# A change to a kernel

A Trainium2 kernel in raw Bass. Each change is traced through the code before it is run; then its result is given, and at the end why.

## The inputs

From the reference program:

~~~python
kernel_name = 'mk_decoder_preln_d2_seqx_r8_7fca3c'
~~~

The reference program's inputs, by name, type and shape:

~~~text
x: float32 [4, 256, 128]
ctx_1024: float32 [4, 256, 128]
mask_BxS2_ik0: int32 [4, 256]
L0_attn_wq: float32 [128, 128]
L0_attn_wk: float32 [128, 128]
L0_attn_wv: float32 [128, 128]
L0_xattn_Wq: float32 [128, 128]
L0_xattn_Wk: float32 [128, 128]
L0_xattn_Wv: float32 [128, 128]
L0_xattn_Wo: float32 [128, 128]
L0_xattn_W_bias: float32 [256, 256]
L0_ffn_w_gate: float32 [8, 128]
L0_ffn_w_in: float32 [8, 512, 128]
L0_ffn_w_out: float32 [8, 128, 512]
L1_attn_Wq: float32 [128, 128]
L1_attn_bq: float32 [128]
L1_attn_Wk: float32 [128, 128]
L1_attn_bk: float32 [128]
L1_attn_Wv: float32 [128, 128]
L1_attn_bv: float32 [128]
L1_attn_Wo: float32 [128, 128]
L1_attn_bo: float32 [128]
L1_xattn_WQ: float32 [128, 128]
L1_xattn_WK: float32 [128, 128]
L1_xattn_WV: float32 [128, 128]
L1_xattn_WO: float32 [128, 128]
L1_ffn_Wg: float32 [4, 128, 4]
L1_ffn_bg: float32 [4, 4]
L1_ffn_W1: float32 [4, 128, 512]
L1_ffn_b1: float32 [4, 512]
L1_ffn_W2: float32 [4, 512, 128]
L1_ffn_b2: float32 [4, 128]
~~~

## The kernel

This version passes the check below. Parts that the changes do not touch are left out, as marked.

~~~python
import concourse.bass as bass
from concourse import mybir
from contextlib import ExitStack
B, T, D = 4, 256, 128
H, DH = 16, 8
P = 128
NT = B * T // P
TPB = T // P
HALF = B * T // 2
HPG = 4
G = H // HPG
QUAD = P // HPG
MAXROW = 3 * DH
E0, F0 = 8, 512
# ... lines 15 to 20 stand in the diff
        self.engine, self.semaphore, self.base, self.n = engine, semaphore, 0, 0
    def mark(self, instruction):
        instruction.then_inc(self.semaphore, 1)
        self.n += 1
    def wait(self):
        self.engine.wait_ge(self.semaphore, self.base + self.n)
    def step(self, instruction):
        self.mark(instruction)
        self.wait()
    def loop(self, i, per):
        self.outer, self.per = self.base + self.n, per
        self.base, self.n = i * per + self.outer, 0
    def end(self, count):
        assert self.n == self.per, self.n
        self.base, self.n = self.outer + count * self.per, 0
def decoder_kernel(nc, w, out):
    f32, f32r, bf16 = mybir.dt.float32, mybir.dt.float32r, mybir.dt.bfloat16
    ALU, ACT, AX = mybir.AluOpType, mybir.ActivationFunctionType, mybir.AxisListType
    ds = bass.ds
    ctx = ExitStack()
    with ctx:
        def sb(name, shape, dt=f32):
            return ctx.enter_context(nc.sbuf_tensor(name, shape, dt))
        def sem(name):
            return ctx.enter_context(nc.semaphore(name))
        x = sb("x", [P, NT, D])
        ident = sb("ident", [P, P])
# ... lines 48 to 52 left out
        first_row = sb("first_row", [P, P])
        diag = sb("diag", [P, P])
        diag_h = sb("diag_h", [P, H])
        tie0 = sb("tie0", [P, E0, E0])
        tie1 = sb("tie1", [P, E1, E1])
        wgate0 = sb("wgate0", [P, E0])
        wi0 = sb("wi0", [P, E0, F0 // P, D])
        wo0 = sb("wo0", [P, E0, F0 // P, D])
# ... lines 61 to 70 left out
        selr = sb("selr", [P, 2, G, 2, P], f32r)
        mean_w = sb("mean_w", [P, P])
        halfs = sb("halfs", [P, NT])
        v1_tok = sb("v1_tok", [P, NT, D])
        k1hi = sb("k1hi", [P, B * T], f32r)
        k1lo = sb("k1lo", [P, B * T], f32r)
        maskf = sb("maskf", [P, NT])
        early = ExitStack()
        def sb_early(name, shape, dt=f32):
            return early.enter_context(nc.sbuf_tensor(name, shape, dt))
        rope = sb_early("rope", [P, 2, T])
        w0 = sb_early("w0", [P, 5, D])
        ctxT = sb_early("ctxT", [P, B * T])
        wctx = sb_early("wctx", [P, 4, D])
# ... lines 85 to 93 stand in the diff
        w2hi = sb("w2hi", [P, E1, FC, D], f32r)
        w2lo = sb("w2lo", [P, E1, FC, D], f32r)
        cwT = sb("cwT", [P, 2, HALF], f32r)
        sel_er = sb("sel_er", [P, E1, P], f32r)
# ... lines 98 to 102 left out
        xnT = sb("xnT", [P, B * T])
        big = sb("big", [P, 8192])
        bigr = sb("bigr", [P, 8192], f32r)
        ps = ctx.enter_context(nc.psum_tensor("ps", [P, 8, 512], f32))
# ... lines 107 to 116 stand in the diff
        km = bigr[:, 4096:8192].rearrange("p (h t) -> p h t", h=H)
        vaug = sb("vaug", [P, TPB, H, QUAD])
        nmax = sb("nmax", [P, TPB, G, P])
        prob = big[:, 0:4096].rearrange("p (s n) -> p s n", s=8)
# ... lines 121 to 159 left out
        oNT = sb("oNT", [P, TPB, P])
        rs = sb("rs", [P, TPB, H])
        S = {}
        def s(name):
            if name not in S:
                S[name] = sem(name)
            return S[name]
        LAYERS = ("at0", "xa0", "ff0", "at1", "xa1", "ff1")
        def ln(L, each):
            return each * LAYERS.index(L)
        block = ctx.enter_context(nc.Block())
        def wait(engine, semaphore, value):
            if not isinstance(value, int) or value > 0:
                engine.wait_ge(semaphore, value)
# ... lines 174 to 185 left out
        def pipelined(slot, beside={}, early={}):
# ... lines 187 to 198 left out
        def _(sp):
            def load(name, dst, src):
                sp.dma_start(dst, src).then_inc(s("ld_" + name), 16)
            load("x", x[:, :, :], w["x"].rearrange("(n p) d -> p n d", p=P))
            load("w0", w0[:, :, :], w["w0"])
# ... lines 204 to 213 stand in the diff
            load("at1", bo1[:, :], w["bo1"].partition_broadcast(P))
            load("at1", sincos[:, :, :], w["sincos"])
            load("at1", diag[:, :], w["diag"])
            load("at1", diag_h[:, :], w["diag_h"])
# ... lines 218 to 220 left out
            load("xa1", mask_i[:, :], w["mask"])
            load("ff1", wg1[:, :, :], w["wg1"])
            load("ff1", bg1[:, :, :], w["bg1"].partition_broadcast(P))
            load("ff1", b1[:, :, :], w["b1"])
# ... lines 225 to 233 stand in the diff
                        sp.wait_ge(s(L + "_stkev"), g + 1)
                    else:
                        sp.wait_ge(s(L + "_kev"), 2 * (b - 1) + g // 2 + 1)
                        sp.wait_ge(s(L + "_s"), H * (b - 1) + HPG * g + HPG)
                    for j in range(HPG):
# ... lines 239 to 246 stand in the diff
            padded_keys("xa1")
            rows = out.rearrange("(n p) d -> p n d", p=P)
            for hf in range(2):
                n = slice(4 * hf, 4 * hf + 4)
                sp.wait_ge(s("final"), hf + 1)
                sp.dma_start(rows[:, n, :], x[:, n, :]).then_inc(s("stored"), 16)
            sp.wait_ge(s("stored"), 32)
        @block.gpsimd
        def _(pool):
            own = OwnOrder(pool, s("pool_own"))
            pool.sem_inc(s("ff1_pad"), 2)
            pool.memset(halfs[:, :], -0.5).then_inc(s("const"), 1)
            pool.memset(mean_w[:, :], 1.0 / T).then_inc(s("const"), 1)
            pool.memset(nmax[:, :, :, :], 0.0).then_inc(s("const"), 1)
            pool.memset(vaug[:, :, :, :], 0.0).then_inc(s("const"), 1)
            pool.memset(km[:, :, :].bitcast(f32), 0.0).then_inc(s("const"), 1)
# ... lines 263 to 273 stand in the diff
                own.step(pool.tensor_scalar(vare[:, n], mv[:, n, 1], LN_EPS, None, ALU.add))
                pool.tensor_tensor(rstd[:, n], vare[:, n], halfs[:, n], ALU.pow).then_inc(s("ln_rstd"), 1)
            def head_values(L, vals, b, g):
                pool.wait_ge(s(L + "_pv"), G * b + g + 1)
                pool.tensor_copy(vaug[:, :, HPG * g:HPG * g + HPG, 0:DH],
                                 vals[:, ds(TPB * b, TPB), HPG * DH * g:HPG * DH * (g + 1)]
# ... lines 280 to 304 stand in the diff
                pool.wait_ge(s("xa0_dne"), 2 * hf + 2)
                pool.tensor_tensor(ratio[:, c], ratio[:, c], weights[:, c], ALU.mult).then_inc(s("xa0_rat"), 1)
            for hf in range(2):
                rstds("xa0", hf)
# ... lines 309 to 354 left out
            def round_(r):
                for u in range(2 * E1):
# ... lines 357 to 360 left out
                    pool.tensor_tensor(cur[:, c], cur[:, c], yw[:, u % 2, :], ALU.add).then_inc(s("ff1_pad"), 1)
# ... lines 362 to 364 left out
        def _(act):
            for L in ("at0", "xa1"):
                act.sem_inc(s(L + "_exp"), 2)
# ... lines 368 to 387 stand in the diff
                    act.activation(qk[:, g, :, :], ps[:, FIRST_BANKS[g], :].rearrange("p (a t) -> p a t", a=2),
                                   ACT.Identity, bias=one_row[:, :]).then_inc(s(L + "_stkev"), 1)
            def evacuate_queries(L, b, g):
                act.wait_ge(s(L + "_qst"), G * (b - 1) + g + 1)
                act.activation(qk[:, g, 0, :], ps[:, 6, 0:T], ACT.Identity, bias=one_row[:, :]
                               ).then_inc(s(L + "_qev"), 1)
            def evacuate_keys(L, b, gg):
                act.wait_ge(s(L + "_kst"), 2 * (b - 1) + gg + 1)
                for g in (2 * gg, 2 * gg + 1):
# ... lines 397 to 422 stand in the diff
                act.activation(weights[:, c], ps[:, 2 * hf, :], ACT.Copy).then_inc(s("xa0_dne"), 1)
                act.wait_ge(s("xa0_dn"), 2 * hf + 2)
                act.activation(ratio[:, c], ps[:, 2 * hf + 1, :], ACT.Copy, scale=0.5).then_inc(s("xa0_dne"), 1)
            def attention(L, causal, early={}):
                def slot(k, b):
                    if queries := stacked(QUERIES_OUT, k, b):
                        evacuate_queries(L, *queries)
                    if keys := stacked(KEYS_OUT, k, b):
# ... lines 431 to 436 stand in the diff
                        if h % HPG == 0:
                            act.wait_ge(s(L + "_pv"), G + G * bb + h // HPG - 1)
                        c = slice(P if causal else 0, TPB * T)
                        act.activation(prob[:, h % 8, c], ps[:, 2 + h % 2, c], ACT.Exp, scale=DH ** -0.5
                                       ).then_inc(s(L + "_exp"), 1)
                    if k in (1, 9) and b >= 1:
                        gg = k // 8
                        act.wait_ge(s(L + "_pv"), G + G * (b - 1) + 2 * gg + 2)
                        act.activation(oT[:, 2 * gg:2 * gg + 2, :], ps[:, 4, :].rearrange("p (g t) -> p g t", g=2),
                                       ACT.Copy).then_inc(s(L + "_oT"), 1)
                    if causal and k == 14 and b >= 1:
                        act.wait_ge(s(L + "_onT"), b)
# ... lines 449 to 455 stand in the diff
                act.wait_ge(s("xa0_q"), hf + 1)
                act.activation(gate_q[:, hf * HALF:hf * HALF + HALF], ps[:, 4 + hf, :], ACT.Tanh, scale=0.5
                               ).then_inc(s("xa0_th"), 1)
            for k in range(2):
                act.wait_ge(s("we_pe"), 4 * (k + 1))
                act.activation(we0[:, 4 * k:4 * k + 4, :], ps[:, 4 + k, :].rearrange("p (e d) -> p e d", d=D),
                               ACT.Copy).then_inc(s("we_ev"), 1)
            for hf in range(2):
                evacuate_xnT("ff0", hf)
            for hf in range(2):
                act.wait_ge(s("ctx_k1"), hf + 1)
                act.activation(k1hi[:, hf * HALF:hf * HALF + HALF], ps[:, 6 + hf, :], ACT.Copy).then_inc(s("ctx_hi"), 1)
# ... lines 468 to 470 left out
            def rounded_weights(experts):
                for e in experts:
                    act.activation(w1hi[:, e, :], w1f[:, e, :], ACT.Copy)
                    act.activation(w2hi[:, e, :, :], w2f[:, e, :, :], ACT.Copy).then_inc(s("w1_hi"), 1)
# ... lines 475 to 565 left out
            def gate_rows(Hf, hf, bank=7):
                act.wait_ge(s("ff1_ct"), Hf + 1)
                act.activation(cwT[0:2 * E1, hf, :], ps[0:2 * E1, bank, :], ACT.Copy).then_inc(s("ff1_ctev"), 1)
            def round_(r, last):
                U0, H0 = 2 * E1 * r, 2 * r
                for u in range(2 * E1):
# ... lines 572 to 580 left out
                    if u == 5 and not last:
# ... lines 582 to 588 stand in the diff
            with act.Fori(0, R1 - 1) as r:
# ... lines 590 to 592 left out
        def _(dve):
            own = OwnOrder(dve, s("dve_own"))
# ... lines 595 to 602 left out
            def ln_stats(L, hf):
                tiles = range(4 * hf, 4 * hf + 4)
                own.wait()
                for n in tiles:
                    own.mark(v.bn_stats(stats[:, n, :], x[:, n, :]))
                own.wait()
                for n in tiles:
                    v.bn_aggr(mv[:, n, :], stats[:, n, :]).then_inc(s("ln_mv"), 1)
            def ln_normalise(L, hf):
                dve.wait_ge(s("ln_rstd"), ln(L, 2) + hf + 1)
# ... lines 613 to 616 left out
            ln_stats("at0", 0)
# ... lines 618 to 653 stand in the diff
                v.reciprocal(weights[:, c], weights[:, c]).then_inc(s("xa0_rec"), 1)
            def attention(L, causal, next_layer, beside={}, early={}):
                def slot(k, b):
                    p = b - 1
# ... lines 658 to 663 stand in the diff
                        ln_normalise(next_layer, 0)
# ... lines 665 to 735 left out
            def gates_before(lps, bias, tie, n, E):
# ... lines 737 to 752 left out
                own.step(v.tensor_tensor(lsel[:, 0:m], selh[:, 0:m], lv, ALU.mult))
                own.step(v.tensor_reduce(half_sum[:, 0:n], lsel[:, 0:m].rearrange("p (n e) -> p n e", e=E), AX.X, ALU.add))
                return v.tensor_tensor(dif[:, 0:m].rearrange("p (n e) -> p n e", e=E), lv3,
# ... lines 756 to 762 stand in the diff
            dve.wait_ge(s("ff0_th"), 1)
            v.scalar_tensor_tensor(cw[:, :], dif[:, :], 1.0, selh[:, :], ALU.add, ALU.mult).then_inc(s("ff0_cw"), 1)
# ... lines 765 to 810 left out
            def blocks(b):
                if b >= 1:
                    dve.wait_ge(s("at1_out"), b)
                for a in range(2):
                    dve.wait_ge(s("at1_kv"), 2 * b + a + 1)
                    halves = bd[:, a, :].rearrange("p (z c) -> p z c", z=2)
# ... lines 817 to 857 left out
            def queries_rest(hf, bank):
                c = slice(hf * HALF, hf * HALF + HALF)
                dve.wait_ge(s("xa1_hi"), hf + 1)
                v.tensor_tensor(qlo[:, 0, c], ps[:, bank, :], qhi[:, 0, c].bitcast(f32), ALU.subtract
# ... lines 862 to 868 stand in the diff
            dve.wait_ge(s("ld_xa1"), 48)
            ln_normalise("xa1", 0)
            queries_rest(0, 0)
            cur = xnT
            def split_cur(hf):
                c = slice(hf * HALF, hf * HALF + HALF)
                own.step(v.tensor_copy(xhi[:, c], cur[:, c]))
                v.tensor_tensor(xlo[:, c], cur[:, c], xhi[:, c].bitcast(f32), ALU.subtract).then_inc(s("ff1_xs"), 1)
# ... lines 877 to 881 left out
            def first_gates():
                dve.wait_ge(s("ln_xnT"), ln("ff1", 2) + 1)
# ... lines 884 to 939 left out
            dve.wait_ge(s("ln_xnT"), ln("ff1", 2) + 2)
# ... lines 941 to 948 left out
        def _(pe):
            for L in ("at0", "xa1"):
                pe.sem_inc(s(L + "_pv"), G)
            pe.sem_inc(s("ff1_dn"), 2)
            def transpose_xn(L, hf, bank=None):
                for i in range(4):
                    n = 4 * hf + i
# ... lines 956 to 998 stand in the diff
                        stack_side(0, g, 1, FIRST_BANKS[g], 1, rows).then_inc(s(L + "_stk"), 1)
                def stack_queries(b, g):
                    if g % 2 == 0:
                        pe.wait_ge(s(L + "_kev"), 2 * (b - 1) + g // 2 + 1)
                    else:
                        pe.wait_ge(s(L + "_qev"), G * (b - 1) + g)
# ... lines 1005 to 1012 stand in the diff
                            pe.wait_ge(s(L + "_qev"), G * (b - 1))
                    if g == 2:
                        pe.wait_ge(s(L + "_qev"), G * (b - 1) + 2)
                    last = stack_side(b, g, 1, 6, g % 2, slice(0, P))
                    if g % 2:
# ... lines 1018 to 1024 stand in the diff
                    elif h % HPG == 0:
                        pe.wait_ge(s(L + "_km%d" % g), 16 * HPG * (b + 1))
                        if b > 0:
                            pe.wait_ge(s(L + "_qev"), G * (b - 1) + g + 1)
# ... lines 1029 to 1035 left out
                def exp_scores(b, h):
                    if h % HPG == 0:
                        if b == 0:
                            pe.wait_ge(s(L + "_km%d" % (h // HPG)), 16 * HPG)
                        pe.wait_ge(s(L + "_mrg"), 1 + G * b + h // HPG + 1)
# ... lines 1041 to 1117 left out
            def aft_sums(hf):
                pe.wait_ge(s("ctx_ek"), 2)
                pe.wait_ge(s("ctx_ekv"), 1)
                for a, src in enumerate((ek, ekv)):
                    for bl in range(2):
                        for t in range(TPB):
# ... lines 1124 to 1135 stand in the diff
                pe.matmul(ps[:, 4 + hf, :], wx0[:, 0, :], xnT[:, hf * HALF:hf * HALF + HALF], start=True, stop=True
                          ).then_inc(s("xa0_q"), 1)
            for hf in range(2):
                pe.wait_ge(s("xa0_y"), hf + 1)
                for n in range(4):
                    tile = 4 * hf + n
# ... lines 1142 to 1148 stand in the diff
                                     start=(c == 0), stop=(c == F0 // P - 1))
# ... lines 1150 to 1156 stand in the diff
                last = pe.matmul(ps[:, 4, n * E0:n * E0 + E0], xnT[:, n * P:n * P + P], wgate0[:, :], start=True, stop=True)
# ... lines 1158 to 1167 left out
            for n in range(NT):
# ... lines 1169 to 1171 left out
                for k in range(2):
                    last = pe.matmul(ps[:, 2 * (n % 2) + k, :], xnT[:, n * P:n * P + P], we0[:, 4 * k:4 * k + 4, :],
                                     start=True, stop=True)
                last.then_inc(s("ff0_y"), 1)
# ... lines 1176 to 1182 stand in the diff
                    pe.wait_ge(s("ff0_pa"), NT)
# ... lines 1184 to 1187 left out
                pe.wait_ge(s("ln_xnT"), ln("at1", 2) + TPB * b // 4 + 1)
# ... lines 1189 to 1203 left out
            def turned_queries(b, a):
# ... lines 1205 to 1208 left out
                rows = (qk1, qk1c)[a]
# ... lines 1210 to 1213 left out
            def keys_values(b, a):
                if b >= 1:
                    pe.wait_ge(s("at1_bd"), b)
                rows = (qk1, qk1c)[a]
# ... lines 1218 to 1292 left out
            def first_logits():
                pe.wait_ge(s("ld_ff1"), 6 * 16)
                pe.wait_ge(s("ln_xnT"), ln("ff1", 2) + 1)
                logits(0, 0, 0, 6)
# ... lines 1297 to 1303 stand in the diff
            def up(U, u):
# ... lines 1305 to 1372 left out
def shape_constants():
# ... lines 1374 to 1381 left out
    sel = np.zeros((P, 2, G, 2, P), f)
    for g in range(G):
        for j in range(HPG):
            for d in range(DH):
                src = (HPG * g + j) * DH + d
# ... lines 1387 to 1446 left out
~~~

## The check

Each version is built for the chip and then run in the instruction-level simulator with its race detector on. The run must end, and the outputs must be finite and agree with the reference within bounds. A version can fail by a data race, a semaphore race, a deadlock, NaN or inf, wrong values, a read of memory that it has not written, or a refusal by the build. The simulator fills memory that was never written with NaN and refuses most reads of bytes that still belong to an earlier tile. The race detector takes semaphore waits and drains, with what follows from them, as order. Queue order serves between TensorE's matmuls and transposes, except in the row-tile case below; on another engine it does not order a compute instruction's write after an earlier compute instruction's read, whatever the distance. It also counts as data races, when nothing orders them, two engines on one PSUM bank and 32-partition quadrant, reads included; two matmuls from different row tiles of one tiling mode into one bank and quadrant; and two Pool instructions in which different Q7 cores both read or both write the same 16 partitions, the cores being counted from each operand's start partition. A wait on an engine's compute instruction covers its earlier compute instructions. Most reads of SBUF or PSUM bytes last written under another tensor's name are refused, padding included.

## Change 1, to the kernel above

~~~diff
--- before.py
+++ after.py
@@ -15,6 +15,7 @@
 E1, F1, R1 = 4, 512, 4
 FC = F1 // P
 FIRST_BANKS = (6, 7, 4, 5)
+LATE_BANKS = (2, 3, 7, 2)
 LN_EPS, Z_EPS = 1e-5, 1e-6
 class OwnOrder:
     def __init__(self, engine, semaphore):
@@ -85,9 +86,9 @@
         wx0 = sb_early("wx0", [P, 2, D])
         wbiasT = sb_early("wbiasT", [P, TPB, T])
         expbT = sb_early("expbT", [P, TPB, T])
-        ek = sb_early("ek", [P, TPB, B, D])
-        ekv = sb_early("ekv", [P, TPB, B, D])
+        ek_ekv = sb_early("ek_ekv", [P, 2, TPB, B, D])
         v_tok = sb_early("v_tok", [P, NT, D])
+        ctx_max = sb_early("ctx_max", [P, TPB, D])
         early.close()
         w1hi = sb("w1hi", [P, E1, F1], f32r)
         w1lo = sb("w1lo", [P, E1, F1], f32r)
@@ -107,10 +108,10 @@
         w1f = wo0[:, 0:E1, :, :].rearrange("p e c d -> p e (c d)")
         w2f = wi0[:, 0:E1, :, :]
         sel = big[:, 4096:6144].rearrange("p (a g i m) -> p a g i m", a=2, g=G, i=2)
+        ek, ekv = ek_ekv[:, 0, :, :, :], ek_ekv[:, 1, :, :, :]
         rot1 = (big[:, 0:1024].rearrange("p (a n) -> p a n", a=2),
                 xn[:, :, :].rearrange("p (a t) d -> p a (t d)", a=2))
         rot2 = tuple(big[:, n:n + 1024].rearrange("p (a n) -> p a n", a=2) for n in (1024, 7168))
-        ctx_max = big[:, 6144:6912].rearrange("p (m k d) -> p m k d", m=3, k=TPB)
         qhi = bigr[:, 0:2048].rearrange("p (a n) -> p a n", a=2)
         qlo = bigr[:, 2048:4096].rearrange("p (a n) -> p a n", a=2)
         qk = sb("qk", [P, G, 2, T], f32r)
@@ -204,10 +205,10 @@
             load("rope", rope[:, :, :], w["rope"])
             load("sel", sel, w["sel"])
             load("sel", one_row[:, :], w["one_row"])
-            load("xa0", wx0[:, :, :], w["wx0"])
-            load("xa0", wbiasT[:, :, :], w["wbiasT"])
-            load("gate0", wgate0[:, :], w["wgate0"])
-            load("gate0", tie0[:, :, :], w["tie0"].partition_broadcast(P))
+            load("l0", wx0[:, :, :], w["wx0"])
+            load("l0", wbiasT[:, :, :], w["wbiasT"])
+            load("l0", wgate0[:, :], w["wgate0"])
+            load("l0", tie0[:, :, :], w["tie0"].partition_broadcast(P))
             load("at1", wqkv1[:, :, :], w["wqkv1"])
             load("at1", bqkv1[:, :, :], w["bqkv1"].partition_broadcast(P))
             load("at1", wo1[:, :], w["wo1"])
@@ -225,9 +226,11 @@
             load("ff1", b2[:, :], w["b2"])
             load("ff1", tie1[:, :, :], w["tie1"].partition_broadcast(P))
             load("ff1", sel_e[:, :, :], w["sel_e"])
-            load("ff0", wi0[:, :, :, :], w["wi0"])
-            load("ff0", wo0[:, :, :, :], w["wo0"])
-            def padded_keys(L):
+            def expert_weights(part):
+                e = slice(2 * (part // 2), 2 * (part // 2) + 2)
+                dst, src = ((wi0, "wi0"), (wo0, "wo0"))[part % 2]
+                load("ff0", dst[:, e, :, :], w[src][:, e, :, :])
+            def padded_keys(L, between=lambda n: None):
                 for n in range(B * G):
                     b, g = n // G, n % G
                     if b == 0:
@@ -239,8 +242,9 @@
                         rows = slice(QUAD * j, QUAD * j + QUAD)
                         sp.dma_start(km[rows, HPG * g + j, :].bitcast(f32), qk[rows, g, 1, :].bitcast(f32)
                                      ).then_inc(s(L + "_km%d" % g), 16)
+                    between(n)
             sp.wait_ge(s("const"), 6)
-            padded_keys("at0")
+            padded_keys("at0", lambda n: expert_weights(n - G) if G <= n < G + E0 else None)
             sp.wait_ge(s("we_pe"), E0)
             load("w1", w1f, w["w1"])
             load("w1", w2f, w["w2"])
@@ -263,11 +267,6 @@
             pool.wait_ge(s("const"), 5)
             pool.memset(vaug[:, :, :, DH:DH + 1], 1.0).then_inc(s("const"), 1)
             pool.wait_ge(s("const"), 6)
-            pool.memset(cwT[:, :, :].bitcast(f32), 0.0).then_inc(s("ff1_zero"), 1)
-            pool.memset(sel_er[:, :, :].bitcast(f32), 0.0).then_inc(s("ff1_zero"), 1)
-            pool.memset(first_row[:, :], 0.0).then_inc(s("at1_row"), 1)
-            pool.wait_ge(s("at1_row"), 1)
-            pool.memset(first_row[0:1, :], 1.0).then_inc(s("at1_row"), 1)
             def rstds(L, hf):
                 n = slice(4 * hf, 4 * hf + 4)
                 pool.wait_ge(s("ln_mv"), ln(L, NT) + 4 * hf + 4)
@@ -280,25 +279,53 @@
                                  .rearrange("p k (h d) -> p k h d", d=DH)).then_inc(s(L + "_vaug"), 1)
             for hf in range(2):
                 rstds("at0", hf)
+            pool.wait_ge(s("ld_sel"), 32)
+            pool.tensor_copy(selr[:, :, :, :, :], sel).then_inc(s("sel_r"), 1)
             for n, a in enumerate((1, 0)):
                 pool.wait_ge(s("at0_rot"), 4 + 2 * (n + 1))
-                pool.tensor_tensor(rot1[1][:, a, :], rot1[1][:, a, :], rot2[1][:, a, :], ALU.add).then_inc(s("at0_sum1"), 1)
-            pool.wait_ge(s("ctx_mx"), 1)
-            for k in range(TPB):
-                pool.tensor_tensor(ek[:, k, :, :], ek[:, k, :, :],
-                                   ctx_max[:, 2, k:k + 1, :].broadcast_to([P, B, D]), ALU.subtract).then_inc(s("ctx_kd"), 1)
-            pool.wait_ge(s("ld_xa0"), 32)
-            pool.tensor_tensor(expbT[:, :, :], wbiasT[:, :, :], wbiasT[:, :, :], ALU.subtract).then_inc(s("ctx_kd"), 1)
+                pool.tensor_tensor(rot1[0][:, a, T:2 * T], rot1[0][:, a, T:2 * T], rot2[0][:, a, T:2 * T], ALU.add
+                                   ).then_inc(s("at0_sum1"), 1)
             for n, a in enumerate((1, 0)):
                 pool.wait_ge(s("at0_hi"), 2 + n + 1)
+                pool.tensor_tensor(qlo[:, a, T:2 * T], rot1[0][:, a, T:2 * T], qhi[:, a, T:2 * T].bitcast(f32),
+                                   ALU.subtract).then_inc(s("at0_lo1"), 1)
+            pool.wait_ge(s("at0_vev"), 1)
+            for g in range(G):
+                head_values("at0", v_tok, 0, g)
+            pool.wait_ge(s("ld_rope"), 16)
+            for n, a in enumerate((1, 0)):
+                for part, rows in enumerate((rot1[1], rot2[1])):
+                    pool.wait_ge(s("at0_raw"), 2 * n + part + 1)
+                    halves = rows[:, a, :].rearrange("p (b t) -> p b t", b=2)
+                    own.mark(pool.tensor_tensor(halves, halves, rope[:, part:part + 1, :].broadcast_to([P, 2, T]),
+                                                ALU.mult))
+                own.wait()
+                pool.tensor_tensor(rot1[1][:, a, :], rot1[1][:, a, :], rot2[1][:, a, :], ALU.add).then_inc(s("at0_sum1"), 1)
+            for n, a in enumerate((1, 0)):
+                pool.wait_ge(s("at0_hi"), 4 + n + 1)
                 pool.tensor_tensor(qlo[:, a, HALF:2 * HALF], rot1[1][:, a, :], qhi[:, a, HALF:2 * HALF].bitcast(f32),
                                    ALU.subtract).then_inc(s("at0_lo1"), 1)
+            def context_differences(k):
+                pool.wait_ge(s("ctx_mx"), 1)
+                pool.tensor_tensor(ek[:, k, :, :], ek[:, k, :, :],
+                                   ctx_max[:, k:k + 1, :].broadcast_to([P, B, D]), ALU.subtract).then_inc(s("ctx_kd"), 1)
             pool.wait_ge(s("at0_vev"), 2)
-            for b in range(B):
+            for b in range(1, B):
                 for g in range(G):
                     head_values("at0", v_tok, b, g)
+                    if b == 1 and g >= G - TPB:
+                        context_differences(g - (G - TPB))
+                    if b == 2 and g == 0:
+                        pool.wait_ge(s("ld_l0"), 64)
+                        pool.tensor_tensor(expbT[:, :, :], wbiasT[:, :, :], wbiasT[:, :, :], ALU.subtract
+                                           ).then_inc(s("ctx_kd"), 1)
             pool.wait_ge(s("ctx_ek"), 1)
-            pool.tensor_tensor(ekv[:, :, :, :], ek[:, :, :, :], ekv[:, :, :, :], ALU.mult).then_inc(s("ctx_ekv"), 1)
+            pool.tensor_tensor(ekv, ek, ekv, ALU.mult).then_inc(s("ctx_ekv"), 1)
+            pool.memset(cwT[:, :, :].bitcast(f32), 0.0).then_inc(s("zeroed"), 1)
+            pool.memset(sel_er[:, :, :].bitcast(f32), 0.0).then_inc(s("zeroed"), 1)
+            pool.memset(first_row[:, :], 0.0).then_inc(s("zeroed"), 1)
+            pool.wait_ge(s("zeroed"), 3)
+            pool.memset(first_row[0:1, :], 1.0).then_inc(s("zeroed"), 1)
             def ratios(hf):
                 c = slice(hf * HALF, hf * HALF + HALF)
                 pool.wait_ge(s("xa0_rec"), hf + 1)
@@ -368,20 +395,30 @@
                 act.sem_inc(s(L + "_oT"), 1)
             act.sem_inc(s("ff1_ctev"), 1)
             act.sem_inc(s("ff1_cwb"), 1)
-            for name, dst, src in (("ctx", ctxT[:, :], "ctxT"), ("ctx", wctx[:, :, :], "wctx"),
-                                   ("ident", ident[:, :], "ident")):
+            for name, dst, src in (("ident", ident[:, :], "ident"), ("ctx", ctxT[:, :], "ctxT"),
+                                   ("ctx", wctx[:, :, :], "wctx")):
                 act.dma_start(dst, w[src]).then_inc(s("ld_" + name), 16)
             def evacuate_xnT(L, hf, bank=None):
                 act.wait_ge(s("ln_xT"), ln(L, 2) + hf + 1)
                 act.activation(xnT[:, hf * HALF:hf * HALF + HALF], ps[:, bank or 6 + hf, :], ACT.Copy
                                ).then_inc(s("ln_xnT"), 1)
-            def context(tiles):
-                for n in tiles:
-                    b, jt = n // TPB, n % TPB
-                    act.wait_ge(s("ctx_pe"), n + 1)
-                    act.activation(ek[:, jt, b, :], ps[:, 4 + n % 2, 0:D], ACT.Copy)
-                    act.activation(ekv[:, jt, b, :], ps[:, 4 + n % 2, D:2 * D], ACT.Copy)
-                    act.activation(v1_tok[:, n, :], ps[:, 4 + n % 2, 2 * D:3 * D], ACT.Copy).then_inc(s("ctx_ev"), 1)
+            def context(n, bank):
+                b, jt = n // TPB, n % TPB
+                act.wait_ge(s("ctx_pe"), n + 1)
+                act.activation(ek_ekv[:, :, jt, b, :], ps[:, bank, 0:2 * D].rearrange("p (a d) -> p a d", a=2), ACT.Copy)
+                act.activation(v1_tok[:, n, :], ps[:, bank, 2 * D:3 * D], ACT.Copy).then_inc(s("ctx_ev"), 1)
+            def self_values(hf, bank):
+                act.wait_ge(s("at0_v"), hf + 1)
+                act.activation(v_tok[:, 4 * hf:4 * hf + 4, :], ps[:, bank, :].rearrange("p (n d) -> p n d", d=D),
+                               ACT.Copy).then_inc(s("at0_vev"), 1)
+            def raw_projection(n):
+                k = (2, 3, 0, 1)[n]
+                act.wait_ge(s("at0_qk"), 4 + n + 1)
+                act.activation((rot1[1], rot2[1])[k % 2][:, k // 2, :], ps[:, LATE_BANKS[n], :], ACT.Copy
+                               ).then_inc(s("at0_raw"), 1)
+            def rotated(ready, a, cols, source):
+                act.wait_ge(*ready)
+                act.activation(qhi[:, a, cols], source, ACT.Copy).then_inc(s("at0_hi"), 1)
             def evacuate_first_stacks(L):
                 for g in range(G):
                     act.wait_ge(s(L + "_stk"), g + 1)
@@ -397,26 +434,30 @@
                     act.wait_ge(s(L + "_km%d" % g), 16 * HPG * b)
                 act.activation(qk[:, 2 * gg:2 * gg + 2, 1, :], ps[:, 6, :].rearrange("p (g t) -> p g t", g=2),
                                ACT.Identity, bias=one_row[:, :]).then_inc(s(L + "_kev"), 1)
-            def rotated(hf):
+            context(0, 4)
+            context(1, 5)
+            evacuate_xnT("at0", 0)
+            context(2, 4)
+            rotated((s("at0_sum"), 1), 1, slice(0, T), rot1[0][:, 1, 0:T])
+            evacuate_xnT("at0", 1)
+            rotated((s("at0_sum"), 2), 0, slice(0, T), rot1[0][:, 0, 0:T])
+            context(3, 5)
+            self_values(0, 4)
+            evacuate_first_stacks("at0")
+            for n, a in enumerate((1, 0)):
+                rotated((s("at0_sum1"), n + 1), a, slice(T, 2 * T), rot1[0][:, a, T:2 * T])
+            def rotated_late():
                 for n, a in enumerate((1, 0)):
-                    act.wait_ge(s(("at0_sum", "at0_sum1")[hf]), n + 1)
-                    act.activation(qhi[:, a, hf * HALF:hf * HALF + HALF], rot1[hf][:, a, :], ACT.Copy
-                                   ).then_inc(s("at0_hi"), 1)
-            context(range(NT // 2))
-            for hf in range(2):
-                evacuate_xnT("at0", hf)
-            for hf in range(2):
-                act.wait_ge(s("at0_v"), hf + 1)
-                act.activation(v_tok[:, 4 * hf:4 * hf + 4, :], ps[:, 6 + hf, :].rearrange("p (n d) -> p n d", d=D),
-                               ACT.Copy).then_inc(s("at0_vev"), 1)
-            rotated(0)
-            context(range(NT // 2, NT))
-            evacuate_first_stacks("at0")
-            rotated(1)
-            act.wait_ge(s("ctx_kd"), TPB)
-            act.activation(ek[:, :, :, :], ek[:, :, :, :], ACT.Exp).then_inc(s("ctx_ek"), 1)
-            act.wait_ge(s("ctx_kd"), TPB + 1)
-            act.activation(expbT[:, :, :], expbT[:, :, :], ACT.Exp).then_inc(s("ctx_ek"), 1)
+                    rotated((s("at0_sum1"), 2 + n + 1), a, slice(HALF, 2 * HALF), rot1[1][:, a, :])
+            def late_values():
+                self_values(1, 7)
+                act.wait_ge(s("at0_lo1"), 2)
+            def context_keys():
+                act.wait_ge(s("ctx_kd"), TPB)
+                act.activation(ek, ek, ACT.Exp).then_inc(s("ctx_ek"), 1)
+            def context_bias():
+                act.wait_ge(s("ctx_kd"), TPB + 1)
+                act.activation(expbT[:, :, :], expbT[:, :, :], ACT.Exp).then_inc(s("ctx_ek"), 1)
             def evacuate_aft_sums(hf):
                 c = slice(hf * HALF, hf * HALF + HALF)
                 act.wait_ge(s("xa0_dn"), 2 * hf + 1)
@@ -431,6 +472,10 @@
                         evacuate_keys(L, *keys)
                     if b == B and not causal and k == AFT_SLOT + 1:
                         evacuate_aft_sums(0)
+                    if not causal and b == 2 and k == 3:
+                        context_keys()
+                    if not causal and b == 2 and k == 14:
+                        context_bias()
                     if head := lagging(k, b, 7):
                         bb, h = head
                         act.wait_ge(s(L + "_s"), H * bb + h + 1)
@@ -449,7 +494,10 @@
                         act.activation(oNT[:, :, :], ps[:, 7, 0:TPB * P].rearrange("p (t n) -> p t n", t=TPB),
                                        ACT.Copy).then_inc(s(L + "_onTev"), 1)
                 pipelined(slot, {9: lambda: evacuate_xnT("ff1", 0, 1)} if causal else {}, early)
-            attention("at0", False)
+            attention("at0", False, {0: lambda: raw_projection(0), 1: lambda: raw_projection(1),
+                                     2: lambda: raw_projection(2), 4: lambda: raw_projection(3), 6: late_values,
+                                     9: lambda: context(4, 7), 11: lambda: context(5, 7), 12: rotated_late,
+                                     13: lambda: context(6, 7), 15: lambda: context(7, 7)})
             evacuate_aft_sums(1)
             for hf in range(2):
                 evacuate_xnT("xa0", hf)
@@ -582,7 +630,7 @@
                         gate_tanh(H0 + 2)
             gate_tanh(0)
             gelus(0, 0)
-            act.wait_ge(s("ff1_zero"), 2)
+            act.wait_ge(s("zeroed"), 2)
             gate_rows(0, 0, 6)
             evacuate_xnT("ff1", 1, 5)
             spread_weights(0, 0)
@@ -618,36 +666,33 @@
             ln_stats("at0", 1)
             ln_normalise("at0", 0)
             ln_normalise("at0", 1)
-            dve.wait_ge(s("ld_sel"), 32)
-            own.mark(v.tensor_copy(selr[:, :, :, :, :], sel))
             dve.wait_ge(s("ld_rope"), 16)
-            def rotate(hf, n, a):
-                for part_, dst in enumerate((rot1[hf], rot2[hf])):
-                    dve.wait_ge(s("at0_qk"), 4 * hf + 2 * n + part_ + 1)
-                    v.tensor_tensor(dst[:, a, :].rearrange("p (b t) -> p b t", b=2),
-                                    ps[:, 2 * a + part_, :].rearrange("p (b t) -> p b t", b=2),
-                                    rope[:, part_:part_ + 1, :].broadcast_to([P, 2, T]), ALU.mult
+            def rotate(b, a):
+                c = slice(b * T, b * T + T)
+                for part_, dst in enumerate((rot1[0], rot2[0])):
+                    dve.wait_ge(s("at0_qk"), 2 * (1 - a) + part_ + 1)
+                    v.tensor_tensor(dst[:, a, c], ps[:, 2 * a + part_, c], rope[:, part_, :], ALU.mult
                                     ).then_inc(s("at0_rot"), 1)
             def rotated_sum(n, a):
                 dve.wait_ge(s("at0_rot"), 2 * (n + 1))
-                v.tensor_tensor(rot1[0][:, a, :], rot1[0][:, a, :], rot2[0][:, a, :], ALU.add).then_inc(s("at0_sum"), 1)
+                v.tensor_tensor(rot1[0][:, a, 0:T], rot1[0][:, a, 0:T], rot2[0][:, a, 0:T], ALU.add
+                                ).then_inc(s("at0_sum"), 1)
             def rotated_rest(n, a):
                 dve.wait_ge(s("at0_hi"), n + 1)
-                v.tensor_tensor(qlo[:, a, 0:HALF], rot1[0][:, a, :], qhi[:, a, 0:HALF].bitcast(f32), ALU.subtract
+                v.tensor_tensor(qlo[:, a, 0:T], rot1[0][:, a, 0:T], qhi[:, a, 0:T].bitcast(f32), ALU.subtract
                                 ).then_inc(s("at0_lo"), 1)
-            rotate(0, 0, 1)
+            def context_maxima():
+                dve.wait_ge(s("ctx_ev"), NT)
+                v.tensor_reduce(ctx_max[:, :, :], ek.rearrange("p k b d -> p k d b"), AX.X, ALU.max
+                                ).then_inc(s("ctx_mx"), 1)
+            rotate(0, 1)
             rotated_sum(0, 1)
-            rotate(0, 1, 0)
+            rotate(0, 0)
             rotated_rest(0, 1)
             rotated_sum(1, 0)
-            rotate(1, 0, 1)
+            rotate(1, 1)
             rotated_rest(1, 0)
-            rotate(1, 1, 0)
-            dve.wait_ge(s("ctx_ev"), NT)
-            own.mark(v.tensor_tensor(ctx_max[:, 0, :, :], ek[:, :, 0, :], ek[:, :, 1, :], ALU.max))
-            own.step(v.tensor_tensor(ctx_max[:, 1, :, :], ek[:, :, 2, :], ek[:, :, 3, :], ALU.max))
-            v.tensor_tensor(ctx_max[:, 2, :, :], ctx_max[:, 0, :, :], ctx_max[:, 1, :, :], ALU.max
-                            ).then_inc(s("ctx_mx"), 1)
+            rotate(1, 0)
             def reciprocal_weights(hf):
                 c = slice(hf * HALF, hf * HALF + HALF)
                 dve.wait_ge(s("xa0_dne"), 2 * hf + 1)
@@ -658,6 +703,8 @@
                     if b == B and k == AFT_SLOT:
                         dve.wait_ge(s(L + "_res"), TPB + 2 * TPB)
                         ln_stats(next_layer, 0)
+                    if b == 1 and not causal and k == 6:
+                        context_maxima()
                     if b == B and not causal and k == AFT_SLOT + 1:
                         reciprocal_weights(0)
                     if b == B and k == AFT_SLOT + 1:
@@ -756,7 +803,7 @@
                                        half_sum[:, 0:n].unsqueeze(2).broadcast_to([P, n, E]), ALU.subtract)
             for hf in range(2):
                 ln_normalise("ff0", hf)
-            dve.wait_ge(s("ld_gate0"), 32)
+            dve.wait_ge(s("ld_l0"), 64)
             dve.wait_ge(s("ff0_lg"), 1)
             gates_before(ps[:, 4, 0:NT * E0].rearrange("p (n e) -> p n e", e=E0), None, tie0[:, :, :], NT, E0
                          ).then_inc(s("ff0_dif"), 1)
@@ -862,7 +909,7 @@
                                 ).then_inc(s("xa1_lo"), 1)
             def constants():
                 dve.wait_ge(s("ld_ff1"), 6 * 16)
-                dve.wait_ge(s("ff1_zero"), 2)
+                dve.wait_ge(s("zeroed"), 2)
                 own.mark(v.tensor_copy(sel_er[0:2 * E1, :, :], sel_e[:, :, :]))
                 own.mark(v.tensor_scalar(maskf[:, :], mask_i[:, :], 0, None, ALU.not_equal))
                 own.wait()
@@ -956,43 +1003,42 @@
                     pe.wait_ge(s("ln_xn"), ln(L, NT) + n + 1)
                     last = pe.transpose(ps[:, bank or 6 + hf, i * P:i * P + P], xn[:, n, :], ident[:, :])
                 last.then_inc(s("ln_xT"), 1)
-            def context(tiles):
-                for n in tiles:
-                    if n >= 2:
-                        pe.wait_ge(s("ctx_ev"), n - 1)
-                    pe.matmul(ps[:, 4 + n % 2, 0:3 * D], ctxT[:, n * P:n * P + P], wctx[:, 0:3, :], start=True, stop=True
-                              ).then_inc(s("ctx_pe"), 1)
-            def rotary_projections(hf):
-                c = slice(hf * HALF, hf * HALF + HALF)
-                for n, k in enumerate((2, 3, 0, 1)):
-                    if hf:
-                        pe.wait_ge(s("at0_rot"), n + 1)
-                    pe.matmul(ps[:, k, :], w0[:, k, :], xnT[:, c], start=True, stop=True).then_inc(s("at0_qk"), 1)
+            def context(n, bank):
+                pe.matmul(ps[:, bank, 0:3 * D], ctxT[:, n * P:n * P + P], wctx[:, 0:3, :], start=True, stop=True
+                          ).then_inc(s("ctx_pe"), 1)
+            def rotary_projection(hf, n, bank):
+                pe.matmul(ps[:, bank, :], w0[:, (2, 3, 0, 1)[n], :], xnT[:, hf * HALF:hf * HALF + HALF],
+                          start=True, stop=True).then_inc(s("at0_qk"), 1)
+            def self_values(hf, bank):
+                for n in range(4):
+                    tile = 4 * hf + n
+                    last = pe.matmul(ps[:, bank, n * D:n * D + D], xnT[:, tile * P:tile * P + P], w0[:, 4, :],
+                                     start=True, stop=True)
+                last.then_inc(s("at0_v"), 1)
             pe.wait_ge(s("ld_ctx"), 32)
-            context(range(NT // 2))
+            context(0, 4)
+            context(1, 5)
             pe.wait_ge(s("ld_ident"), 16)
-            for hf in range(2):
-                transpose_xn("at0", hf)
+            transpose_xn("at0", 0)
+            pe.wait_ge(s("ctx_ev"), 1)
+            context(2, 4)
             pe.wait_ge(s("ld_w0"), 16)
             pe.wait_ge(s("ln_xnT"), ln("at0", 2) + 1)
-            rotary_projections(0)
-            for hf in range(2):
-                pe.wait_ge(s("ln_xnT"), ln("at0", 2) + hf + 1)
-                for n in range(4):
-                    tile = 4 * hf + n
-                    last = pe.matmul(ps[:, 6 + hf, n * D:n * D + D], xnT[:, tile * P:tile * P + P], w0[:, 4, :],
-                                     start=True, stop=True)
-                last.then_inc(s("at0_v"), 1)
-            context(range(NT // 2, NT))
-            rotary_projections(1)
-            def attention(L, causal, k_hi, k_lo, half_ready, before_first, aft_sums=None, beside={}, early={}):
+            for n, k in enumerate((2, 3, 0, 1)):
+                rotary_projection(0, n, k)
+            transpose_xn("at0", 1)
+            pe.wait_ge(s("ctx_ev"), 2)
+            context(3, 5)
+            pe.wait_ge(s("ctx_ev"), 3)
+            self_values(0, 4)
+            def attention(L, causal, k_hi, k_lo, batch_ready, before_first, aft_sums=None, beside={}, early={}):
                 sides = ((qhi[:, 0, :], qlo[:, 0, :]), (k_hi, k_lo))
                 def stack_side(b, g, side, bank, half, rows):
                     c, o = slice(b * T, b * T + T), ps[:, bank, half * T:half * T + T]
                     pe.matmul(o, selr[rows, side, g, 0, :], sides[side][0][rows, c], start=True, stop=False)
                     return pe.matmul(o, selr[rows, side, g, 1, :], sides[side][1][rows, c], start=False, stop=True)
                 def first_stacks():
-                    pe.wait_ge(*half_ready[0])
+                    pe.wait_ge(*batch_ready[0])
                     for g in range(G):
                         rows = slice(QUAD * g, QUAD * g + QUAD)
                         stack_side(0, g, 0, FIRST_BANKS[g], 0, rows)
@@ -1005,8 +1051,8 @@
                     stack_side(b, g, 0, 6, 0, slice(0, P)).then_inc(s(L + "_qst"), 1)
                 def stack_keys(b, g):
                     if g == 0:
-                        if b * T % HALF == 0:
-                            pe.wait_ge(*half_ready[b * T // HALF])
+                        if b in batch_ready:
+                            pe.wait_ge(*batch_ready[b])
                         if b == 1:
                             pe.wait_ge(s(L + "_stkev"), G)
                         else:
@@ -1018,7 +1064,7 @@
                         last.then_inc(s(L + "_kst"), 1)
                 def max_scores(b, h):
                     g, rows, keys = h // HPG, slice(0, P), km[:, h, :]
-                    if b == 0 and g < 2:
+                    if b == 0:
                         rows = slice(QUAD * (h % HPG), QUAD * (h % HPG) + QUAD)
                         keys = qk[rows, g, 1, :]
                         pe.wait_ge(s(L + "_stkev"), g + 1)
@@ -1124,12 +1170,40 @@
                             last = pe.matmul(ps[:, 2 * hf + a, bl * T:bl * T + T], src[:, t, 2 * hf + bl, :],
                                              expbT[:, t, :], start=(t == 0), stop=(t == TPB - 1))
                     last.then_inc(s("xa0_dn"), 1)
-            pe.wait_ge(s("at0_vev"), 2)
-            pe.wait_ge(s("ctx_ev"), NT)
-            attention("at0", False, qhi[:, 1, :], qlo[:, 1, :], ((s("at0_lo"), 2), (s("at0_lo1"), 2)),
-                      lambda: pe.wait_ge(s("at0_rot"), 8), aft_sums)
+            def late_projections(k):
+                if k == 0:
+                    rotary_projection(1, 0, LATE_BANKS[0])
+                elif k == 1:
+                    rotary_projection(1, 1, LATE_BANKS[1])
+                    pe.wait_ge(s("at0_stkev"), 2)
+                    rotary_projection(1, 2, LATE_BANKS[2])
+                elif k == 3:
+                    pe.wait_ge(s("at0_raw"), 1)
+                    rotary_projection(1, 3, LATE_BANKS[3])
+                elif k == 5:
+                    pe.wait_ge(s("at0_raw"), 3)
+                    self_values(1, 7)
+                elif k == 6:
+                    pe.wait_ge(s("at0_raw"), 4)
+            def late_context(n):
+                if n == 4:
+                    pe.wait_ge(s("at0_vev"), 2)
+                else:
+                    pe.wait_ge(s("ctx_ev"), n)
+                context(n, 7)
+            pe.wait_ge(s("sel_r"), 1)
+            pe.wait_ge(s("ln_xnT"), ln("at0", 2) + 2)
+            pe.wait_ge(s("at0_vev"), 1)
+            pe.wait_ge(s("ctx_ev"), NT // 2)
+            attention("at0", False, qhi[:, 1, :], qlo[:, 1, :],
+                      {0: (s("at0_lo"), 2), 1: (s("at0_lo1"), 2), 2: (s("at0_lo1"), 4)},
+                      lambda: pe.wait_ge(s("at0_rot"), 8), aft_sums,
+                      early={0: lambda: late_projections(0), 1: lambda: late_projections(1),
+                             3: lambda: late_projections(3), 5: lambda: late_projections(5),
+                             6: lambda: late_projections(6), 8: lambda: late_context(4), 10: lambda: late_context(5),
+                             12: lambda: late_context(6), 14: lambda: late_context(7)})
             aft_sums(1)
-            pe.wait_ge(s("ld_xa0"), 32)
+            pe.wait_ge(s("ld_l0"), 64)
             for hf in range(2):
                 transpose_xn("xa0", hf)
                 pe.wait_ge(s("ln_xnT"), ln("xa0", 2) + hf + 1)
@@ -1142,7 +1216,7 @@
                     last = pe.matmul(ps[:, hf, n * D:n * D + D], yT[:, tile * P:tile * P + P], wx0[:, 1, :],
                                      start=True, stop=True)
                 last.then_inc(s("xa0_o"), 1)
-            pe.wait_ge(s("ld_ff0"), 32)
+            pe.wait_ge(s("ld_ff0"), E0 * 16)
             for e in range(E0):
                 for c in range(F0 // P):
                     last = pe.matmul(ps[:, 4 + e // 4, (e % 4) * D:(e % 4) * D + D], wi0[:, e, c, :], wo0[:, e, c, :],
@@ -1150,7 +1224,7 @@
                 last.then_inc(s("we_pe"), 1)
             for hf in range(2):
                 transpose_xn("ff0", hf)
-            pe.wait_ge(s("ld_gate0"), 32)
+            pe.wait_ge(s("ld_l0"), 64)
             pe.wait_ge(s("we_ev"), 2)
             pe.wait_ge(s("ln_xnT"), ln("ff0", 2) + 2)
             for n in range(NT):
@@ -1176,7 +1250,7 @@
             pe.wait_ge(s("ctx_vme"), 1)
             pe.wait_ge(s("ff0_dif"), 1)
             pe.wait_ge(s("ld_at1"), 8 * 16)
-            pe.wait_ge(s("at1_row"), 2)
+            pe.wait_ge(s("zeroed"), 4)
             transpose_xn("at1", 0, QT)
             def qkv_tiles(b):
                 if b == 0:
@@ -1297,7 +1371,7 @@
             def late_tokens():
                 pe.wait_ge(s("xa1_stkev"), G)
                 transpose_xn("xa1", 1, 7)
-            attention("xa1", True, k1hi[:, :], k1lo[:, :], ((s("xa1_lo"), 1), (s("xa1_lo"), 2)), lambda: None,
+            attention("xa1", True, k1hi[:, :], k1lo[:, :], {0: (s("xa1_lo"), 1), 2: (s("xa1_lo"), 2)}, lambda: None,
                       beside={8: lambda: transpose_xn("ff1", 0, 1), 11: first_logits},
                       early={3: late_tokens, 5: lambda: query_projection(1, 7)})
             pe.wait_ge(s("w1_lo"), 2 * E1)
~~~

### Trace

1. The diff in order.
- `LATE_BANKS = (2, 3, 7, 2)` is added.
- `ek`, `ekv` become views of `ek_ekv`; `ctx_max` leaves `big` for the early region.
- Loads: `ld_l0` replaces `ld_xa0` and `ld_gate0`; `ld_ff0` becomes eight DMAs inside `padded_keys`.
- Pool: the zero memsets move late under `zeroed`; the `sel` copy and part of the rotary work move to Pool; context differences are threaded through `head_values`.
- ACT: contexts, values and rotations are reordered, partly into early slots.
- DVE: rotation is per batch, maxima are one reduce at b=1, k=6.
- PE: projections for half 1 and contexts 4 to 7 run in early slots; `max_scores` at b=0 uses `qk` for every group; `batch_ready` is a dict.

2. Early region in KiB per partition: rope 2, w0 2.5, ctxT 4, wctx 2, wx0 1, wbiasT 2, expbT 2, ek_ekv 8, v_tok 4, ctx_max 1, total 28.5. The later tensors are w1hi, w1lo, w2hi, w2lo at 8 each, so 32, before `cwT` starts. `ctx_max` lies at 27.5 to 28.5, under `w2lo`, and no zeroed tensor lies under an early one. The region's end does not grow.

3. Loads. `ld_l0` gets 4 × 16 = 64, and every printed wait asks 64. `between(n)` runs for n = 4 to 11, so parts 0 to 7: e = 0:2, 2:4, 4:6, 6:8, each for `wi0` and `wo0`. That is 8 × 16 = 128 = `E0 * 16`. Full coverage, full count.

4. `zeroed`: can 2 be met by other increments? All four come from Pool, in order: cwT, sel_er, first_row, first_row[0:1]. Waits of 2 cover the first two, the wait of 4 covers all, and Pool's own wait of 3 precedes the overlapping memset.

5. PE prologue: context 0 in bank 4, 1 in bank 5, transpose in bank 6, `ctx_ev` ≥ 1, context 2 in bank 4, projections in banks 2, 3, 0, 1, transpose in bank 7, `ctx_ev` ≥ 2, context 3 in bank 5, `ctx_ev` ≥ 3, values in bank 4. ACT evacuates in the order 0, 1, xnT 0, 2, rotated, xnT 1, rotated, 3, values. Each `ctx_ev` wait of PE names an earlier ACT step. ACT's `at0_sum` 1 needs only `at0_qk` 2, which PE issues before the second transpose. No cycle appears. Before attention PE waits `ln_xnT` 2, `at0_vev` 1 and `ctx_ev` 4, which frees banks 6, 7, 4 and 5 for the first stacks.

6. DVE: `rotate(0, 1)` waits `at0_qk` 1 and 2, reading banks 2, 3; `rotate(0, 0)` waits 3 and 4, banks 0, 1. `at0_rot` reaches 2, 4, 6, 8. Pool waits 6 and 8 for columns T:2T and then `at0_hi` 3 and 4, which ACT gives after `at0_sum1` 1 and 2. `at0_lo` 2 follows `rotate(1, 1)`, so late projection 0 finds bank 2 read; `at0_rot` 8 guards the first scores.

7. Late projections: bank 2 (k=2), bank 3 (k=3), bank 7 (k=0) after `at0_stkev` 2, bank 2 again (k=1) after `at0_raw` 1. Values in bank 7 wait `at0_raw` 3, whose third increment is bank 7's evacuation. Slot 6 waits `at0_raw` 4. ACT evacuates at slots 0, 1, 2, 4 and 6, each after the matching PE slot or one needing no later PE work. Contexts 4 to 7 use bank 7 with `at0_vev` 2, then `ctx_ev` 5, 6, 7. Later use of bank 7 in b=1 follows ACT exponentials that come after slot 15 on ACT, as far as printed lines show.

8. Does `raw_projection` overwrite `xn` while PE reads it? `at0_qk` 5 is behind both transposes on PE, and the Trainium skill says matmuls complete in program order. Do exponentials overwrite `rot1[0]`, since `prob` is `big[:, 0:4096]`? Head 0 is exponentiated at ACT slot 7; `late_values` at slot 6 waits `at0_lo1` 2, which is Pool's last read of rot1[0] and rot2[0]. DVE's reads are behind `at0_lo` 2 through the stacks. `sel` at 4096:6144 and rot2[1] at 7168:8192 lie outside `prob`.

9. Pool's late rotary: n=0, a=1 takes raw 1 and 2, which are k=2 and k=3, hence row 1 of rot1[1] and rot2[1]. n=1 takes raw 3 and 4, row 0. `own.wait()` separates the products from the sum; `at0_hi` 5 and 6 separate the sum from the difference. `at0_lo1` ends at 4, the value batch 2 waits for; batch 1 waits 2. Batch 3 uses the same half as batch 2.

10. Context chain: ACT evacuates context 7 at slot 15 of b=0; DVE reduces at b=1, k=6 after `ctx_ev` 8, input [P, 2, 128, 4] over its last axis, output [P, 2, 128]. Pool subtracts after `head_values` (1,2) and (1,3), which need `at0_pv` 7 and 8, that is, b=0 work. ACT at b=2, k=3 waits `ctx_kd` 2; at k=14 it waits 3, which needs `at0_pv` 9, the first group of b=1. No wait looks ahead to a slot it blocks. `ekv` is multiplied after `ctx_ek` 1, and PE waits `ctx_ekv`.

11. `max_scores` at b=0 now reads `qk[rows, g, 1, :]` for g = 2, 3. Ready: `stkev` g+1. Row tiles: consecutive reuse of a score bank follows the scheme already running for heads 0 to 7; the waits (1029 to 1035) are left out. Can ACT's `evacuate_keys` for b=1, gg=1 overwrite while head 15 is unread? It waits `kst` 2, on stacks that wait `qev` 2. Group 1's query evacuation must follow the exponential scores of heads 4 to 7, which lag the maxima, so K2, K3 come late in b=0 or in b=1. The slot constants are left out, so this closes only by that reasoning and not by a printed line.

12. Operands: Pool touches SBUF only; ACT and DVE read PSUM; Pool's `selr` copy writes f32r, as its `qlo` subtraction does. The ACT context read is 256 columns viewed [P, 2, 128], matching `ek_ekv[:, :, jt, b, :]`.

13. No fault is established. The riskiest access is the b=0 key read of step 11, resting on hidden slots; next is `prob` over rot1[0], closed by `act.wait_ge(s("at0_lo1"), 2)`. The forecast is a pass, with a data race as the main alternative.

Verdict before the run: it passes the check (chance of passing: 73 in 100).

### Result

The version passed the check. It also gave the right result on a Trainium2 chip.

## Why change 1 passed

A near version was refused by the build:

~~~text
AssertionError: ran out of SBUF while allocating tensor oNT (dt.float32[128, 2, 128]); need 1024B, have 864B (base=228480, top=229344)
  line 1515, in kernel: decoder_kernel(nc, w, out)
  line 160, in decoder_kernel: oNT = sb("oNT", [P, TPB, P])
  line 44, in sb: return ctx.enter_context(nc.sbuf_tensor(name, shape, dt))
~~~

From that version to this one (the hunks that bear on the fault; 13 others are left out):

~~~diff
--- before.py
+++ after.py
@@ -89,4 +89,5 @@
         ek_ekv = sb_early("ek_ekv", [P, 2, TPB, B, D])
         v_tok = sb_early("v_tok", [P, NT, D])
+        ctx_max = sb_early("ctx_max", [P, TPB, D])
         early.close()
         w1hi = sb("w1hi", [P, E1, F1], f32r)
@@ -107,9 +108,9 @@
         w1f = wo0[:, 0:E1, :, :].rearrange("p e c d -> p e (c d)")
         w2f = wi0[:, 0:E1, :, :]
+        sel = big[:, 4096:6144].rearrange("p (a g i m) -> p a g i m", a=2, g=G, i=2)
         ek, ekv = ek_ekv[:, 0, :, :, :], ek_ekv[:, 1, :, :, :]
         rot1 = (big[:, 0:1024].rearrange("p (a n) -> p a n", a=2),
                 xn[:, :, :].rearrange("p (a t) d -> p a (t d)", a=2))
         rot2 = tuple(big[:, n:n + 1024].rearrange("p (a n) -> p a n", a=2) for n in (1024, 7168))
-        ctx_max = sb_early("ctx_max", [P, TPB, D])
         qhi = bigr[:, 0:2048].rearrange("p (a n) -> p a n", a=2)
         qlo = bigr[:, 2048:4096].rearrange("p (a n) -> p a n", a=2)
~~~

The tightest place is SBUF space. `ctx_max` used to be a view of `big`, so it cost nothing; now it is its own tensor of TPB × D × 4 = 1024 B per partition. The line that keeps this free is `ctx_max = sb_early("ctx_max", [P, TPB, D])` standing before `early.close()`. The early tensors add up to 28.5 KiB, and `w1hi`, `w1lo`, `w2hi` and `w2lo`, 8 KiB each, take the same 32 KiB afterwards, so the peak does not rise.

The near version called `sb_early` for `ctx_max` after `early.close()`, among the views that follow `bigr`. Nothing printed closes that stack again, so the 1024 B stayed allocated on top of `bigr`. The message shows `oNT` needing 1024 B with 864 B left (229344 − 228480): 160 B short. Without that kilobyte `oNT` starts at 227456 and ends at 228480, and `rs` (128 B) ends at 228608, below the top.

The rule, an allocation must fit under `top`, comes from the message. The Trainium skill's SBUF page gives 224 KiB active and about 208 KiB usable after the DMA-descriptor scratch; the message's `top` lies 32 B under 224 KiB, and nothing printed says whether `base` already counts that scratch, so the message decides here.

The reuse is safe in time: `ctx_max` is last read before `ctx_kd` 2, which leads through `ctx_ek`, PE and `we_pe` to the `w1` load. The writer of `w2lo` is left out, so no printed line shows that it follows this load; the race detector's pass settles that.

The trace in hindsight. Step 2 decided it: the sum of 28.5 KiB under 32 KiB recounts correctly, and `ctx_max` standing inside that sum is what separates this version from the refused one, though the step formed no total for the whole of SBUF and did not ask when the later tensors are first written. Step 8's closing line, `act.wait_ge(s("at0_lo1"), 2)`, holds on recount.

Step 11 rested on left-out slot constants, and step 7 on unseen lines for the later use of bank 7. The pass settles both for the simulator and its race detector. The chip run shows only that the result was right there.

To carry over. When a view of an existing buffer becomes its own tensor, check whether its allocation stands before or after the close of the scope whose bytes are reused, and add its size to the peak in the latter case, if the tensors allocated after the close already outgrow the scope, as here; in the former, add only the excess, if the scope then outgrows all the tensors allocated after the close.
